# A change to a kernel

A Trainium2 kernel in raw Bass. Each change is traced through the code before it is run; then its result is given, and at the end why.

## The inputs

From the reference program:

~~~python
kernel_name = 'mk_macaron_d1_jaxref_r4_7fba70'
~~~

The reference program's inputs, by name, type and shape:

~~~text
L0_attn_x: float32 [8, 512, 256]
L0_attn_ln1_g: float32 [256]
L0_attn_ln1_b: float32 [256]
L0_attn_ln2_g: float32 [256]
L0_attn_ln2_b: float32 [256]
L0_attn_time_decay: float32 [256]
L0_attn_time_first: float32 [256]
L0_attn_tm_k: float32 [1, 1, 256]
L0_attn_tm_v: float32 [1, 1, 256]
L0_attn_tm_r: float32 [1, 1, 256]
L0_attn_Wk: float32 [256, 256]
L0_attn_Wv: float32 [256, 256]
L0_attn_Wr: float32 [256, 256]
L0_attn_Wo: float32 [256, 256]
L0_attn_cm_k: float32 [1, 1, 256]
L0_attn_cm_r: float32 [1, 1, 256]
L0_attn_Wck: float32 [1024, 256]
L0_attn_Wcr: float32 [256, 256]
L0_attn_Wcv: float32 [256, 1024]
L0_ffn_W: float32 [32, 256, 256]
L0_ffn_b: float32 [32, 256]
L0_ffn_ids: int32 [8]
L0_ffn_weights: float32 [8]
~~~

## The kernel

This version passes the check below. Parts that the changes do not touch are left out, as marked.

~~~python
from contextlib import ExitStack
import concourse.bass as bass
from concourse import mybir
ALU = mybir.AluOpType
ACT = mybir.ActivationFunctionType
F32 = mybir.dt.float32
F32R = mybir.dt.float32r
P = 128
EPS = 1e-5
NEG = -1e38
VECTORS = ["ln1_g", "ln1_b", "ln2_g", "ln2_b", "time_decay", "time_first", "tm_k", "tm_v", "tm_r", "cm_k", "cm_r"]
def build(nc, x, ffn_w, ffn_b, ids, gates, vectors, wk, wv, wr, wo, wcr, wck, wcv, out):
    B, T, C = x.shape
    HID = wck.shape[1]
    K = ids.shape[0]
    N_ADAPTERS = ffn_w.shape[0]
    CH = C // P
    NT = T // P
# ... lines 19 to 24 stand in the diff
        def sb(name, shape, dt=F32):
            return ctx.enter_context(nc.sbuf_tensor(name, shape, dt))
        def sem(name):
            return ctx.enter_context(nc.semaphore(name))
        ident = sb("ident", [P, P])
        vec = sb("vec", [P, len(VECTORS), CH])
        V = {n: vec[:, i, :] for i, n in enumerate(VECTORS)}
        decay = sb("decay", [P, CH])
        nhalf = sb("nhalf", [P, NT])
        minus = sb("minus", [P, NT])
        eps = sb("eps", [P, NT])
# ... lines 36 to 45 left out
        wk_sb, wv_sb, wr_sb, wo_sb, wcr_sb = (sb(n, [P, CH, C]) for n in ("wk_sb", "wv_sb", "wr_sb", "wo_sb", "wcr_sb"))
        wck_hi = sb("wck_hi", [P, CH, HID], F32R)
        wck_lo = sb("wck_lo", [P, CH, HID], F32R)
        wcv_hi = sb("wcv_hi", [P, HB, C], F32R)
        wcv_lo = sb("wcv_lo", [P, HB, C], F32R)
        x1 = [sb(f"x1_{i}", [P, NT, C]) for i in range(2)]
        xs = [sb(f"xs_{i}", [P, NT, C]) for i in range(2)]
        norm_x = sb("norm_x", [P, NT, C])
# ... lines 54 to 57 left out
        kinds = ("x", "x1", "xa", "x2")
        bn = {k: sb(f"bn_{k}", [P, NT, 6]) for k in kinds}
        mv = {k: sb(f"mv_{k}", [P, NT, 2]) for k in kinds}
        negm = {k: sb(f"negm_{k}", [P, NT]) for k in kinds}
        vare = {k: sb(f"vare_{k}", [P, NT]) for k in kinds}
        rstd = {k: sb(f"rstd_{k}", [P, NT]) for k in kinds}
        both = sb("both", [P, NT])
        rboth = sb("rboth", [P, NT])
        ffn_in = sb("ffn_in", [P, CH, T])
        h1 = sb("h1", [P, CH, PAD])
        h2 = sb("h2", [P, CH, PAD])
        dr = sb("dr", [P, CH, T])
        dcr = sb("dcr", [P, CH, T])
        xk = sb("xk", [P, CH, T])
# ... lines 72 to 79 stand in the diff
        rwkv = sb("rwkv", [P, CH, T])
        xck = rwkv
        work = sb("work", [P, 9 * CH * PAD])
        pp, aa, bb, z2, z, eb_v, eb_s, e_s, e_v = (
            work[:, i * CH * PAD:(i + 1) * CH * PAD].rearrange("p (h t) -> p h t", h=CH) for i in range(9))
        sel = work[:, 0:K * CH * C].rearrange("p (k h o) -> p k h o", k=K, h=CH)
        at = K * CH * C
        wck_raw = work[:, at:at + CH * HID].rearrange("p (h o) -> p h o", h=CH)
        at += CH * HID
        wcv_raw = work[:, at:at + HB * C].rearrange("p (h o) -> p h o", h=HB)
        assert at + HB * C <= 9 * CH * PAD
        k_ps = ctx.enter_context(nc.psum_tensor("k_ps", [P, CH, T], F32))
        v_ps = ctx.enter_context(nc.psum_tensor("v_ps", [P, CH, T], F32))
        ring = [ctx.enter_context(nc.psum_tensor(f"ring{i}", [P, T], F32)) for i in range(4)]
        s_const, s_vec, s_small, s_ids, s_sel, s_pads = (sem(n) for n in ("s_const", "s_vec", "s_small", "s_ids", "s_sel", "s_pads"))
        s_wload = {n: sem(f"s_load_{n}") for n in ("wk", "wv", "wr", "wo", "wcr", "wck", "wcv")}
        s_decay, s_decay_neg, s_decay_rows, s_gates = (sem(n) for n in ("s_decay", "s_decay_neg", "s_decay_rows", "s_gates"))
        s_gate_rows, s_bias_ps, s_bias, s_ffn_acc = (sem(n) for n in ("s_gate_rows", "s_bias_ps", "s_bias", "s_ffn_acc"))
        s_wo, s_wcv_half, s_wck_hi, s_wcv_hi, s_wlo = (sem(n) for n in ("s_wo", "s_wcv_half", "s_wck_hi", "s_wcv_hi", "s_wlo"))
        x_loaded, stored = sem("x_loaded"), sem("stored")
        bn_done = {k: sem(f"bn_done_{k}") for k in kinds}
        mv_done = {k: sem(f"mv_done_{k}") for k in kinds}
        rs_steps = {k: sem(f"rs_steps_{k}") for k in kinds}
        normed = {k: sem(f"normed_{k}") for k in kinds}
        rs1_steps = sem("rs1_steps")
        xa_done, xb_done, x2b_done, xs_done = (sem(n) for n in ("xa_done", "xb_done", "x2b_done", "xs_done"))
        turned = {k: sem(f"turned_{k}") for k in kinds}
        ffn1_in, ffn2_in, h1_done, h2_done = (sem(n) for n in ("ffn1_in", "ffn2_in", "h1_done", "h2_done"))
        d1_done, d2_done = sem("d1_done"), sem("d2_done")
        xk_done, xv_done, xr_done, xck_done, xcr_done = (sem(n) for n in ("xk_done", "xv_done", "xr_done", "xck_done", "xcr_done"))
        xck_hi_done, xck_lo_done = sem("xck_hi_done"), sem("xck_lo_done")
        y1_ps, y2_ps, o_ps, r_ps, kp_ps, vp_ps, cr_ps, kk_ps, kv_ps = (
# ... lines 112 to 118 stand in the diff
            sem(n) for n in ("bb_done", "ev_done", "aa_done", "t1_done", "t2_done", "t3_done", "den_done"))
# ... lines 120 to 130 stand in the diff
            order = LOW if any(u[0] == stage for u in LOW) else HIGH
            at = [u[0] for u in order].index(stage)
            step = j
            while True:
                at -= 1
                if at < 0:
# ... lines 137 to 152 stand in the diff
                at = len(carriers)
                carriers.append(at)
                if engine is nc.vector:
                    engine.memset(carried[:, at:at + 1], 0.0)
                else:
                    engine.tensor_tensor(carried[:, at:at + 1], nhalf[:, 0:1], nhalf[:, 0:1], ALU.add)
        def tok_dram(a, b):
            return a[b, :, :].rearrange("(t p) c -> p t c", p=P)
        def tok_bank(tile, i):
            return tile[:, i * TB:(i + 1) * TB, :]
        def bank3(bank):
            return bank.rearrange("p (t c) -> p t c", t=TB)
        def steps(eng, step):
            for j in range(LAG):
                step(j, j % 2)
            with eng.Fori(LAG, B - 1, 2) as j:
# ... lines 169 to 174 left out
        def _(sp):
            sp.sem_inc(stored, 16)
            sp.dma_start(ids_row[:, :], ids.rearrange("(a k) -> a k", a=1)).then_inc(s_ids, 16)
            sp.dma_start(x1[0][:, :, :], tok_dram(x, 0)).then_inc(x_loaded, 16)
# ... lines 179 to 183 left out
            def load(j, q):
                if isinstance(j, int) and (j == 0 or j >= B):
# ... lines 186 to 188 left out
                sp.wait_ge(x_loaded, 16 * (j - 1) + 16)
                sp.dma_start(x1[q][:, :, :], tok_dram(x, j)).then_inc(x_loaded, 16)
            def store(b, q):
                if has(b):
                    sp.wait_ge(stored, 16 * b + 16)
                    sp.wait_ge(x3_done, 2 * b + 2 + SEED)
                    sp.dma_start(tok_dram(out, b), xs[q][:, :, :]).then_inc(stored, 16)
            first, end = 3, 7
            for j in range(first):
                load(j, j % 2)
            with sp.Fori(first, end - 1, 2) as j:
                for i in range(2):
                    load(j + i, (first + i) % 2)
                    store(j + i - 3, (first + i - 3) % 2)
# ... lines 203 to 207 left out
        def _(pe):
            def product32(bank, stationary, moving, first, last):
                return nc.tensor.matmul(bank, stationary, moving, start=first, stop=last)
            def product_split(bank, stationary, moving, first, last):
                (sh, sl), (mh, ml) = stationary, moving
                nc.tensor.matmul(bank, sh, mh, start=first, stop=False)
                nc.tensor.matmul(bank, sh, ml, start=False, stop=False)
                return nc.tensor.matmul(bank, sl, mh, start=False, stop=last)
            def turn(stage, kind, tile, b, j):
                for h in range(CH):
                    take_bank(pe, stage, h, j)
                    if h == 0:
                        pe.wait_ge(normed[kind], b + 1)
                    for t in range(NT):
                        last = nc.tensor.transpose(bank_of(stage, h)[:, t * P:(t + 1) * P], tile[:, t, h * P:(h + 1) * P], ident[:, :])
                    last.then_inc(turned[kind], 1)
            def to_tokens(stage, src, w, done, j):
                for i in range(BANKS):
                    take_bank(pe, stage, i, j)
                    for t in range(TB):
                        tok = (i * TB + t) * P
                        for h in range(CH):
                            last = product32(bank_of(stage, i)[:, t * C:(t + 1) * C], src[:, h, tok:tok + P], w[:, h, :],
                                             h == 0, h == CH - 1)
                    last.then_inc(done, 1)
# ... lines 233 to 240 left out
            def front_k(f):
                if isinstance(f, int) and f == 0:
                    pe.wait_ge(s_wload["wk"], 16)
# ... lines 244 to 248 left out
            def front_v(f):
                if isinstance(f, int) and f == 0:
                    pe.wait_ge(s_wload["wv"], 16)
                pe.wait_ge(xv_done, 2 * f + 2)
                for o in range(CH):
                    reused(pe, t1_done, 2 * (f - 1) + o + 1, f)
                    to_channels(v_ps[:, o, :], xv, wv_sb, o).then_inc(vp_ps, 1)
            def front_r(f, j):
                if isinstance(f, int) and f == 0:
                    pe.wait_ge(s_wload["wr"], 16)
                pe.wait_ge(xr_done, 2 * f + 2)
                for o in range(CH):
                    take_bank(pe, "r", o, j)
                    to_channels(bank_of("r", o), dr, wr_sb, o).then_inc(r_ps, 1)
            def channel_keys(e, j):
                if isinstance(e, int) and e == 0 or not isinstance(e, int):
# ... lines 265 to 268 left out
                for n in range(HB):
                    stage, i = f"kk{n // 2 * 2}", n % 2
                    take_bank(pe, stage, i, j)
                    for h in range(CH):
                        last = product_split(bank_of(stage, i), (wck_hi[:, h, n * P:(n + 1) * P], wck_lo[:, h, n * P:(n + 1) * P]),
                                             (xck_hi[:, h, :], xck_lo[:, h, :]), h == 0, h == CH - 1)
                    last.then_inc(kk_ps, 1)
            def channel_values(e, t, j):
                i, tok = t // TB, t * P
                if t == 0:
                    pe.wait_ge(s_wcv_hi, 1)
                    pe.wait_ge(s_wlo, 2)
                if t % TB == 0:
# ... lines 282 to 289 stand in the diff
                if t % TB == TB - 1:
                    last.then_inc(kv_ps, 1)
            def step(j, q):
# ... lines 293 to 306 stand in the diff
                        pe.wait_ge(s_ffn_acc, K)
                    pe.wait_ge(ffn1_in, 2 * f + 2)
                    to_tokens("y1", ffn_in, ffn_t, y1_ps, j)
                if has(m):
                    if isinstance(m, int) and m == 0:
                        pe.wait_ge(s_wo, 1)
# ... lines 313 to 318 stand in the diff
                if has(e):
                    channel_values(e, 3, j)
                if has(m):
                    turn("turn_xa", "xa", norm_att, m, j)
                if has(f):
                    front_k(f)
# ... lines 325 to 335 stand in the diff
            act.dma_start(gate_col[:, :], gates.rearrange("(k a) -> k a", a=1)).then_inc(s_small, 16)
            act.dma_start(gates_bc[:, :], gates.rearrange("(a k) -> a k", a=1).broadcast_to([P, K])).then_inc(s_gates, 16)
            act.dma_start(vec[:, :, :], vectors).then_inc(s_vec, 16)
            for n, dst, src in (("wr", wr_sb, wr), ("wk", wk_sb, wk), ("wv", wv_sb, wv), ("wo", wo_sb, wo), ("wcr", wcr_sb, wcr),
                                ("wck", wck_raw, wck), ("wcv", wcv_raw, wcv)):
                act.dma_start(dst[:, :, :], src.rearrange("(h p) o -> p h o", p=P)).then_inc(s_wload[n], 16)
            act.wait_ge(s_vec, 16)
            nc.scalar.activation(decay[:, :], V["time_decay"], ACT.Exp).then_inc(s_decay, 1)
            def evac(kind, dst, done, b):
                for h in range(CH):
                    act.wait_ge(turned[kind], 2 * b + h + 1)
                    nc.scalar.activation(dst[:, h, :], bank_of(f"turn_{kind}", h), ACT.Copy).then_inc(done, 1)
            def evac_affine(kind, dst, done, g, off, b):
                for h in range(CH):
# ... lines 350 to 373 stand in the diff
                    nc.scalar.activation(pos[:, h, 0:T], src[:, h, 0:T], ACT.Relu).then_inc(mid, 1)
                    nc.scalar.activation(neg[:, h, 0:T], src[:, h, 0:T], ACT.Relu, scale=-1.0).then_inc(mid, 1)
                for h in range(CH):
                    act.wait_ge(mid, 4 * m + 2 * h + 2)
                    nc.scalar.activation(pos[:, h, 0:T], pos[:, h, 0:T], ACT.Exp, scale=-1.0)
# ... lines 379 to 387 stand in the diff
                        act.wait_ge(den_done, 2 * m + h + 1)
                        nc.scalar.activation(eb_v[:, h, 0:T], e_v[:, h, 0:T], ACT.Ln).then_inc(ln_done, 1)
# ... lines 390 to 413 stand in the diff
                        nc.scalar.activation(thr[:, h, :], bank_of("r", h), ACT.Tanh, scale=0.5).then_inc(thr_done, 1)
            steps(act, step)
        @block.vector
        def _(dve):
            dve.sem_inc(x3_done, SEED)
            dve.wait_ge(s_decay, 1)
            nc.vector.tensor_scalar(decay[:, :], decay[:, :], -1.0, None, ALU.mult).then_inc(s_decay_neg, 1)
            dve.wait_ge(s_small, 16 * (K + 1))
            dve.wait_ge(s_const, 2)
            nc.vector.tensor_scalar(gate_rows[:, :], gate_rows[:, :], gate_col[:, 0:1], 0.5, ALU.mult, ALU.mult).then_inc(s_gate_rows, 1)
            dve.wait_ge(s_gates, 16)
            nc.vector.tensor_scalar(gates_bc[:, :], gates_bc[:, :], 0.5, None, ALU.mult).then_inc(s_gates, 1)
            def stats(kind, tile, b):
                for t in range(NT):
                    last = nc.vector.bn_stats(bn[kind][:, t, :], tile[:, t, :])
                last.then_inc(bn_done[kind], 1)
                dve.wait_ge(bn_done[kind], b + 1)
                own_wait(nc.vector, b)
                for t in range(NT):
                    last = nc.vector.bn_aggr(mv[kind][:, t, :], bn[kind][:, t, :])
                last.then_inc(mv_done[kind], 1)
            def ffn_weights():
                dve.wait_ge(s_gates, 17)
                dve.wait_ge(s_sel, 16 * K)
                for k in range(K):
                    g = gates_bc[:, k:k + 1]
                    if k == 0:
                        nc.vector.tensor_scalar(ffn_t[:, :, :], sel[:, 0, :, :], g, None, ALU.mult).then_inc(s_ffn_acc, 1)
                    else:
                        dve.wait_ge(s_ffn_acc, k)
                        nc.vector.scalar_tensor_tensor(ffn_t[:, :, :], sel[:, k, :, :], g, ffn_t[:, :, :], ALU.mult, ALU.add).then_inc(s_ffn_acc, 1)
                dve.wait_ge(s_bias_ps, 1)
                nc.vector.tensor_copy(bias_bc[:, :], k_ps[:, 0, 0:C]).then_inc(s_bias, 1)
            def other_weights():
                dve.wait_ge(s_wload["wo"], 16)
                nc.vector.tensor_scalar(wo_sb[:, :, :], wo_sb[:, :, :], 0.5, None, ALU.mult).then_inc(s_wo, 1)
                dve.wait_ge(s_wload["wck"], 16)
                nc.vector.tensor_copy(wck_hi[:, :, :], wck_raw).then_inc(s_wck_hi, 1)
                dve.wait_ge(s_wload["wcv"], 16)
                nc.vector.tensor_scalar(wcv_raw, wcv_raw, 0.5, None, ALU.mult).then_inc(s_wcv_half, 1)
                dve.wait_ge(s_wck_hi, 1)
                nc.vector.tensor_tensor(wck_lo[:, :, :], wck_raw, wck_hi[:, :, :].bitcast(F32), ALU.subtract).then_inc(s_wlo, 1)
# ... lines 456 to 458 left out
                nc.vector.tensor_tensor(wcv_lo[:, :, :], wcv_raw, wcv_hi[:, :, :].bitcast(F32), ALU.subtract).then_inc(s_wlo, 1)
# ... lines 460 to 462 left out
                nc.vector.memset(bb[:, :, 0:1], 0.0).then_inc(s_pads, 1)
            def wkv_exponents(m):
                for h in range(CH):
                    dve.wait_ge(kp_ps, 2 * m + h + 1)
                    nc.vector.tensor_tensor_scan(pp[:, h, 1:PAD], decay[:, h:h + 1].to_broadcast([P, T]), k_ps[:, h, :],
                                                 NEG, ALU.add, ALU.max).then_inc(pp_done, 1)
                for h in range(CH):
                    dve.wait_ge(pp_done, 2 * m + h + 1)
                    nc.vector.scalar_tensor_tensor(z2[:, h, 0:T], pp[:, h, 0:T], decay[:, h:h + 1], k_ps[:, h, :],
                                                   ALU.add, ALU.subtract).then_inc(z2_done, 1)
# ... lines 473 to 478 stand in the diff
                    nc.vector.tensor_tensor_scan(bb[:, h, 1:PAD], eb_s[:, h, 0:T], eb_v[:, h, 0:T], 0.0, ALU.mult, ALU.add).then_inc(bb_done, 1)
                    dve.wait_ge(vp_ps, 2 * m + h + 1)
                    nc.vector.tensor_tensor(z2[:, h, 0:T], eb_v[:, h, 0:T], v_ps[:, h, :], ALU.mult).then_inc(ev_done, 1)
# ... lines 482 to 490 stand in the diff
                    nc.vector.tensor_tensor(e_v[:, h, 0:T], e_v[:, h, 0:T], eb_v[:, h, 0:T], ALU.add).then_inc(den_done, 1)
            def wkv_numerator(m):
                for h in range(CH):
                    dve.wait_ge(t2_done, 2 * m + h + 1)
                    dve.wait_ge(t1_done, 2 * m + h + 1)
                    nc.vector.tensor_tensor(z[:, h, 0:T], z[:, h, 0:T], z2[:, h, 0:T], ALU.add).then_inc(num_done, 1)
            def wkv_reciprocal(m):
                for h in range(CH):
                    dve.wait_ge(dr0_done, 2 * m + h + 1)
                    nc.vector.scalar_tensor_tensor(eb_s[:, h, 0:T], eb_s[:, h, 0:T], 2.0, eb_v[:, h, 0:T], ALU.subtract, ALU.mult,
                                                   reverse0=True).then_inc(rec_done, 1)
            def wkv_quotient(m):
                for h in range(CH):
                    dve.wait_ge(rec_done, 2 * m + h + 1)
                    dve.wait_ge(num_done, 2 * m + h + 1)
                    nc.vector.tensor_tensor(z[:, h, 0:T], z[:, h, 0:T], eb_s[:, h, 0:T], ALU.mult).then_inc(y_done, 1)
            def wkv_gate(m):
                for h in range(CH):
# ... lines 509 to 518 stand in the diff
                nc.vector.scalar_tensor_tensor(tok_bank(thc, i), tok_bank(thc, i), 1.0, bank3(bank_of("kv", i)), ALU.add, ALU.mult).then_inc(kvs_done, 1)
                dve.wait_ge(kvs_done, 2 * e + i + 1)
                dve.wait_ge(xs_done, e + 1)
                nc.vector.tensor_tensor(tok_bank(xs[q], i), tok_bank(xs[q], i), tok_bank(thc, i), ALU.add).then_inc(x2_done, 1)
            def mix(dst, d, h, prev, m, done):
                for c in range(CH):
                    nc.vector.scalar_tensor_tensor(dst[:, c, :], d[:, c, :], V[m][:, c:c + 1], h[:, c, prev:prev + T],
                                                   ALU.mult, ALU.add).then_inc(done, 1)
            def difference(dst, h, ready, b, done):
                for c in range(CH):
# ... lines 529 to 565 stand in the diff
                        dve.wait_ge(xb_done, f + 1)
                        nc.vector.tensor_tensor(tok_bank(x1[q], i), tok_bank(x1[q], i), bank3(bank_of("y1", i)), ALU.add).then_inc(x1_done, 1)
                    dve.wait_ge(x1_done, 2 * f + 2)
                    stats("x1", x1[q], f)
                if has(m):
                    for i in range(BANKS):
                        dve.wait_ge(o_ps, 2 * m + i + 1)
                        dve.wait_ge(xa_done, m + 1)
                        nc.vector.tensor_tensor(tok_bank(xa, i), tok_bank(xa, i), bank3(bank_of("o", i)), ALU.add).then_inc(xa2_done, 1)
                    dve.wait_ge(xa2_done, 2 * m + 2)
                    stats("xa", xa, m)
# ... lines 577 to 582 stand in the diff
                if has(e):
                    value_sum(e, 1, q)
                    dve.wait_ge(x2_done, 2 * e + 2)
                    stats("x2", xs[q], e)
                if has(f):
                    mix(xv, dr, h1, 0, "tm_v", xv_done)
                if has(m):
                    difference(dcr, h2, h2_done, m, d2_done)
                    mix(xck, dcr, h2, 0, "cm_k", xck_done)
                if has(f):
                    wkv_exponents(f)
# ... lines 594 to 599 stand in the diff
                        dve.wait_ge(x2b_done, e + 1)
                        nc.vector.tensor_tensor(tok_bank(xs[q], i), tok_bank(xs[q], i), bank3(bank_of("y2", i)), ALU.add).then_inc(x3_done, 1)
            steps(dve, step)
        @block.gpsimd
        def _(pool):
            nc.gpsimd.memset(ident[:, :], 0.0).then_inc(s_const, 1)
            nc.gpsimd.memset(gate_rows[:, :], 1.0).then_inc(s_const, 1)
            pool.wait_ge(s_const, 1)
            nc.gpsimd.affine_select(out=ident[:, :], in_=ident[:, :], compare_op=ALU.not_equal, fill=1.0, base=0,
                                    pattern=[[-1, P]], channel_multiplier=1).then_inc(s_const, 1)
            nc.gpsimd.memset(nhalf[:, :], -0.5)
# ... lines 611 to 617 left out
            def inverse_std(kind, b):
                pool.wait_ge(mv_done[kind], b + 1)
                nc.gpsimd.tensor_tensor(vare[kind][:, :], mv[kind][:, :, 1], eps[:, :], ALU.add).then_inc(rs_steps[kind], 1)
                nc.gpsimd.tensor_tensor(negm[kind][:, :], mv[kind][:, :, 0], minus[:, :], ALU.mult).then_inc(rs_steps[kind], 1)
                pool.wait_ge(rs_steps[kind], 3 * b + 1)
                nc.gpsimd.tensor_tensor(rstd[kind][:, :], vare[kind][:, :], nhalf[:, :], ALU.pow).then_inc(rs_steps[kind], 1)
                pool.wait_ge(rs_steps[kind], 3 * b + 3)
                own_wait(nc.gpsimd, b)
            def double_inverse_std(f):
                k, c = "x1", 4 * f
                pool.wait_ge(mv_done[k], f + 1)
                nc.gpsimd.tensor_tensor(both[:, :], mv[k][:, :, 1], one_eps[:, :], ALU.mult).then_inc(rs_steps[k], 1)
                nc.gpsimd.tensor_tensor(negm[k][:, :], mv[k][:, :, 0], minus[:, :], ALU.mult).then_inc(rs_steps[k], 1)
# ... lines 631 to 635 left out
                own_wait(nc.gpsimd, f)
            def single_inverse_std(f):
                nc.gpsimd.tensor_tensor(vare["x1"][:, :], mv["x1"][:, :, 1], eps[:, :], ALU.add).then_inc(rs1_steps, 1)
                pool.wait_ge(rs1_steps, 2 * f + 1)
                nc.gpsimd.tensor_tensor(rstd["x1"][:, :], vare["x1"][:, :], nhalf[:, :], ALU.pow).then_inc(rs1_steps, 1)
                pool.wait_ge(rs1_steps, 2 * f + 2)
                own_wait(nc.gpsimd, f)
            def centre_scale(dst, src, kind, scale, done):
                for t in range(NT):
                    last = nc.gpsimd.tensor_scalar(dst[:, t, :], src[:, t, :], negm[kind][:, t:t + 1], scale[:, t:t + 1], ALU.add, ALU.mult)
                last.then_inc(done, 1)
# ... lines 647 to 657 stand in the diff
                        pool.wait_ge(e_done, 2 * m + h + 1)
                        pool.wait_ge(ev_done, 2 * m + h + 1)
                        nc.gpsimd.tensor_tensor(eb_v[:, h, 0:T], e_s[:, h, 0:T], bb[:, h, 0:T], ALU.mult).then_inc(t3_done, 1)
# ... lines 661 to 666 stand in the diff
                    pool.wait_ge(normed["x"], f + 1)
                    add_bias(x1[q][:, :, :], xb_done)
                if has(m):
                    for h in range(CH):
                        pool.wait_ge(r0_done, 2 * m + h + 1)
                        nc.gpsimd.tensor_tensor(eb_s[:, h, 0:T], e_v[:, h, 0:T], eb_v[:, h, 0:T], ALU.mult).then_inc(dr0_done, 1)
                if has(f):
                    double_inverse_std(f)
                    centre_scale(norm_att, x1[q], "x1", rboth, normed["x1"])
                if has(m):
                    inverse_std("xa", m)
                    if has(f):
                        pool.wait_ge(turned["x1"], 2 * f + 2)
                        own_wait(nc.gpsimd, f)
                    centre_scale(norm_att, xa, "xa", rstd["xa"], normed["xa"])
                    if not (isinstance(m, int) and m < 2):
                        pool.wait_ge(stored, 16 * (m - 1) + 16)
                    nc.gpsimd.tensor_tensor(xs[1 - q][:, :, :], x1[1 - q][:, :, :], xa[:, :, :], ALU.add).then_inc(xs_done, 1)
                if has(e):
                    inverse_std("x2", e)
                    centre_scale(norm_x2, xs[q], "x2", rstd["x2"], normed["x2"])
                if has(m):
                    for h in range(CH):
                        pool.wait_ge(xck_hi_done, 2 * m + h + 1)
                        nc.gpsimd.tensor_tensor(xck_lo[:, h, :], xck[:, h, :], xck_hi[:, h, :].bitcast(F32), ALU.subtract).then_inc(xck_lo_done, 1)
                if has(e):
                    pool.wait_ge(normed["x2"], e + 1)
                    add_bias(xs[q][:, :, :], x2b_done)
# ... lines 695 to 700 stand in the diff
    import numpy as _np
    import concourse.bacc as _bacc
    from concourse import mybir as _mybir
    from concourse.bass_utils import run_bass_kernel_spmd as _run
    def given(name):
        return _np.asarray(inputs[name])
    def turned(name):
        return given(name).T
    laid = {
        "x": given("L0_attn_x"),
        "ffn_w": given("L0_ffn_W").transpose(0, 2, 1),
# ... lines 712 to 715 left out
        "wk": turned("L0_attn_Wk"), "wv": turned("L0_attn_Wv"), "wr": turned("L0_attn_Wr"), "wo": turned("L0_attn_Wo"),
        "wcr": turned("L0_attn_Wcr"), "wck": turned("L0_attn_Wck"), "wcv": turned("L0_attn_Wcv"),
# ... lines 718 to 729 left out
~~~

## The check

Each version is built for the chip and then run in the instruction-level simulator with its race detector on. The run must end, and the outputs must be finite and agree with the reference within bounds. A version can fail by a data race, a semaphore race, a deadlock, NaN or inf, wrong values, a read of memory that it has not written, or a refusal by the build. The simulator fills memory that was never written with NaN and refuses most reads of bytes that still belong to an earlier tile.

## Change 1, to the kernel above

~~~diff
--- before.py
+++ after.py
@@ -19,6 +19,9 @@
     HB = HID // P
     BANKS = 2
     TB = NT // BANKS
+    KK_BUFS = 4
+    ACT_HIGHS = (0, 2, 4)
+    POOL_RESTS = (1, 3, 5)
     LAG = 2
     PAD = T + 1
     with ExitStack() as ctx:
@@ -72,8 +75,7 @@
         xv = sb("xv", [P, CH, T])
         xck_hi = sb("xck_hi", [P, CH, T], F32R)
         xck_lo = sb("xck_lo", [P, CH, T], F32R)
-        kk_relu = sb("kk_relu", [P, 2, T])
-        kk_sq = sb("kk_sq", [P, 2, T])
+        kk = sb("kk", [P, KK_BUFS, T])
         kk_hi = sb("kk_hi", [P, HB, T], F32R)
         kk_lo = sb("kk_lo", [P, HB, T], F32R)
         thr = sb("thr", [P, CH, T])
@@ -112,7 +114,9 @@
             sem(n) for n in ("y1_ps", "y2_ps", "o_ps", "r_ps", "kp_ps", "vp_ps", "cr_ps", "kk_ps", "kv_ps"))
         x1_done, xa2_done, kvs_done, x2_done, x3_done = (sem(n) for n in ("x1_done", "xa2_done", "kvs_done", "x2_done", "x3_done"))
         thr_done, thc_done = sem("thr_done"), sem("thc_done")
-        relu_done, sq_done, kkhi_done, kklo_done = (sem(n) for n in ("relu_done", "sq_done", "kkhi_done", "kklo_done"))
+        relu_done, sq_done = sem("relu_done"), sem("sq_done")
+        high_act, high_dve = sem("high_act"), sem("high_dve")
+        rest_pool, rest_dve = sem("rest_pool"), sem("rest_dve")
         pp_done, z2_done, z_done, rect2, rect, eb_done, e_done = (
             sem(n) for n in ("pp_done", "z2_done", "z_done", "rect2", "rect", "eb_done", "e_done"))
         bb_done, ev_done, aa_done, t1_done, t2_done, t3_done, den_done = (
@@ -120,11 +124,15 @@
         ln_done, r0_done, dr0_done, rec_done, num_done, y_done, rwkv_done = (
             sem(n) for n in ("ln_done", "r0_done", "dr0_done", "rec_done", "num_done", "y_done", "rwkv_done"))
         SEED = 2
-        LOW = [("kk0", -2, relu_done, HB, 0), ("kk4", -2, relu_done, HB, 4), ("cr", -2, thc_done, 2, 0), ("turn_x", 0, ffn1_in, 2, 0),
-               ("y1", 0, x1_done, 2, 0), ("o", -1, xa2_done, 2, 0), ("turn_x1", 0, h1_done, 2, 0), ("turn_xa", -1, h2_done, 2, 0),
-               ("r", 0, thr_done, 2, 0)]
-        HIGH = [("kk2", -2, relu_done, HB, 2), ("kk6", -2, relu_done, HB, 6), ("kv", -2, kvs_done, 2, 0),
-                ("turn_x2", -2, ffn2_in, 2, 0), ("y2", -2, x3_done, 2, SEED)]
+        def pair(s, seed=0):
+            return lambda b, i: (s, seed + 2 * b + i + 1)
+        def keys_read(n):
+            return lambda b, i: (relu_done, HB * b + n + i + 1)
+        LOW = [("kk0", -2, keys_read(0)), ("kk4", -2, keys_read(4)), ("turn_x", 0, pair(ffn1_in)), ("y1", 0, pair(x1_done)),
+               ("o", -1, pair(xa2_done)), ("cr", -2, pair(thc_done)), ("turn_x1", 0, pair(h1_done)), ("turn_xa", -1, pair(h2_done)),
+               ("r", 0, pair(thr_done))]
+        HIGH = [("kk2", -2, keys_read(2)), ("kk6", -2, keys_read(6)), ("kv", -2, pair(kvs_done)), ("turn_x2", -2, pair(ffn2_in)),
+                ("y2", -2, pair(x3_done, SEED))]
         def bank_of(stage, i):
             return ring[i if any(u[0] == stage for u in LOW) else 2 + i][:, :]
         def take_bank(pe, stage, i, j):
@@ -137,16 +145,25 @@
                     at, step = len(order) - 1, step - 1
                     if isinstance(step, int) and step < 0:
                         return
-                _, rel, reader, per, first = order[at]
+                _, rel, last_read = order[at]
                 b = step + rel
                 if not isinstance(b, int) or 0 <= b < B:
-                    pe.wait_ge(reader, b * per + first + i + 1)
+                    pe.wait_ge(*last_read(b, i))
                     return
         def reused(eng, s, count, b):
             if not isinstance(b, int) or b > 0:
                 eng.wait_ge(s, count)
         def has(b):
             return not isinstance(b, int) or 0 <= b < B
+        def high_done(b, n):
+            mine = [i for i in range(HB) if (i in ACT_HIGHS) == (n in ACT_HIGHS)]
+            return (high_act if n in ACT_HIGHS else high_dve), len(mine) * b + mine.index(n) + 1
+        def rest_done(b, n):
+            mine = [i for i in range(HB) if (i in POOL_RESTS) == (n in POOL_RESTS)]
+            return (rest_pool if n in POOL_RESTS else rest_dve), len(mine) * b + mine.index(n) + 1
+        def key_rest(engine, eng, b, n):
+            eng.wait_ge(*high_done(b, n))
+            engine.tensor_tensor(kk_lo[:, n, :], kk[:, n % KK_BUFS, :], kk_hi[:, n, :].bitcast(F32), ALU.subtract).then_inc(rest_done(b, n)[0], 1)
         carriers = []
         def own_wait(engine, b):
             if not isinstance(b, int):
@@ -282,8 +299,8 @@
                     take_bank(pe, "kv", i, j)
                 for n in range(HB):
                     if t == 0:
-                        pe.wait_ge(kkhi_done, HB * e + n + 1)
-                        pe.wait_ge(kklo_done, HB * e + n + 1)
+                        pe.wait_ge(*high_done(e, n))
+                        pe.wait_ge(*rest_done(e, n))
                     last = product_split(bank_of("kv", i)[:, t % TB * C:(t % TB + 1) * C],
                                          (kk_hi[:, n, tok:tok + P], kk_lo[:, n, tok:tok + P]),
                                          (wcv_hi[:, n, :], wcv_lo[:, n, :]), n == 0, n == HB - 1)
@@ -293,14 +310,10 @@
                 f, m, e = j, j - 1, j - 2
                 if has(e):
                     channel_keys(e, j)
-                    if isinstance(e, int) and e == 0 or not isinstance(e, int):
-                        pe.wait_ge(s_wload["wcr"], 16)
-                    pe.wait_ge(xcr_done, 2 * e + 2)
-                    to_tokens("cr", dcr, wcr_sb, cr_ps, j)
+                if has(f):
+                    turn("turn_x", "x", norm_x, f, j)
+                if has(e):
                     channel_values(e, 0, j)
-                if has(f):
-                    turn("turn_x", "x", norm_x, f, j)
-                if has(e):
                     channel_values(e, 1, j)
                 if has(f):
                     if isinstance(f, int) and f == 0:
@@ -313,6 +326,10 @@
                     pe.wait_ge(rwkv_done, 2 * m + 2)
                     to_tokens("o", rwkv, wo_sb, o_ps, j)
                 if has(e):
+                    if not isinstance(e, int) or e == 0:
+                        pe.wait_ge(s_wload["wcr"], 16)
+                    pe.wait_ge(xcr_done, 2 * e + 2)
+                    to_tokens("cr", dcr, wcr_sb, cr_ps, j)
                     channel_values(e, 2, j)
                 if has(f):
                     turn("turn_x1", "x1", norm_att, f, j)
@@ -325,11 +342,10 @@
                     front_v(f)
                 if has(e):
                     turn("turn_x2", "x2", norm_x2, e, j)
-                if has(f):
-                    front_r(f, j)
-                if has(e):
                     pe.wait_ge(ffn2_in, 2 * e + 2)
                     to_tokens("y2", ffn_in, ffn_t, y2_ps, j)
+                if has(f):
+                    front_r(f, j)
             steps(pe, step)
         @block.scalar
         def _(act):
@@ -350,24 +366,17 @@
                     act.wait_ge(turned[kind], 2 * b + h + 1)
                     nc.scalar.activation(dst[:, h, 1:PAD], bank_of(f"turn_{kind}", h), ACT.Identity,
                                          scale=V[g][:, h:h + 1], bias=V[off][:, h:h + 1]).then_inc(done, 1)
-            def channel_key(b, stage_of):
-                for n, what in stage_of:
-                    stage, i = f"kk{n // 2 * 2}", n % 2
-                    c = HB * b + n
-                    if what == "relu":
-                        act.wait_ge(kk_ps, c + 1)
-                        nc.scalar.activation(kk_relu[:, i, :], bank_of(stage, i), ACT.Relu).then_inc(relu_done, 1)
-                    elif what == "square":
-                        if n > 1:
-                            act.wait_ge(kklo_done, c - 1)
-                        act.wait_ge(relu_done, c + 1)
-                        nc.scalar.activation(kk_sq[:, i, :], kk_relu[:, i, :], ACT.Square).then_inc(sq_done, 1)
-                    else:
-                        act.wait_ge(sq_done, c + 1)
-                        nc.scalar.activation(kk_hi[:, n, :], kk_sq[:, i, :], ACT.Copy).then_inc(kkhi_done, 1)
-            KEYS = [(n, "relu") for n in range(1)]
-            for n in range(HB):
-                KEYS += ([(n + 1, "relu")] if n + 1 < HB else []) + [(n, "square")] + [(n, "high")]
+            def key_relu(b, n):
+                if n >= KK_BUFS:
+                    act.wait_ge(*rest_done(b, n - KK_BUFS))
+                act.wait_ge(kk_ps, HB * b + n + 1)
+                nc.scalar.activation(kk[:, n % KK_BUFS, :], bank_of(f"kk{n // 2 * 2}", n % 2), ACT.Relu).then_inc(relu_done, 1)
+            def key_square(b, n):
+                act.wait_ge(relu_done, HB * b + n + 1)
+                nc.scalar.activation(kk[:, n % KK_BUFS, :], kk[:, n % KK_BUFS, :], ACT.Square).then_inc(sq_done, 1)
+            def key_high(b, n):
+                act.wait_ge(sq_done, HB * b + n + 1)
+                nc.scalar.activation(kk_hi[:, n, :], kk[:, n % KK_BUFS, :], ACT.Copy).then_inc(high_act, 1)
             def exp_pair(m, src, ready, pos, neg, mid, done):
                 for h in range(CH):
                     act.wait_ge(ready, 2 * m + h + 1)
@@ -379,9 +388,14 @@
                     nc.scalar.activation(neg[:, h, 0:T], neg[:, h, 0:T], ACT.Exp, scale=-1.0).then_inc(done, 1)
             def step(j, q):
                 f, m, e = j, j - 1, j - 2
-                cut = 10
-                if has(e):
-                    channel_key(e, KEYS[:cut])
+                if has(e):
+                    key_relu(e, 0)
+                    for n in range(HB):
+                        if n + 1 < HB:
+                            key_relu(e, n + 1)
+                        key_square(e, n)
+                        if n in ACT_HIGHS:
+                            key_high(e, n)
                 if has(m):
                     act.preload_act_table_set("natural_log_exp_and_others")
                     for h in range(CH):
@@ -390,24 +404,23 @@
                     for h in range(CH):
                         act.wait_ge(ln_done, 2 * m + h + 1)
                         nc.scalar.activation(eb_v[:, h, 0:T], eb_v[:, h, 0:T], ACT.Exp, scale=-1.0).then_inc(r0_done, 1)
-                if has(e):
-                    channel_key(e, KEYS[cut:])
+                if has(f):
+                    evac("x", ffn_in, ffn1_in, f)
+                if has(e):
                     for i in range(BANKS):
                         act.wait_ge(cr_ps, 2 * e + i + 1)
                         nc.scalar.activation(tok_bank(thc, i), bank3(bank_of("cr", i)), ACT.Tanh, scale=0.5).then_inc(thc_done, 1)
                 if has(f):
-                    evac("x", ffn_in, ffn1_in, f)
                     evac_affine("x1", h1, h1_done, "ln1_g", "ln1_b", f)
                 if has(m):
                     evac_affine("xa", h2, h2_done, "ln2_g", "ln2_b", m)
                     for h in range(CH):
                         act.wait_ge(xck_done, 2 * m + h + 1)
                         nc.scalar.activation(xck_hi[:, h, :], xck[:, h, :], ACT.Copy).then_inc(xck_hi_done, 1)
+                if has(e):
+                    evac("x2", ffn_in, ffn2_in, e)
                 if has(f):
                     exp_pair(f, z2, z2_done, eb_v, eb_s, rect2, eb_done)
-                if has(e):
-                    evac("x2", ffn_in, ffn2_in, e)
-                if has(f):
                     exp_pair(f, z, z_done, e_s, e_v, rect, e_done)
                     for h in range(CH):
                         act.wait_ge(r_ps, 2 * f + h + 1)
@@ -473,6 +486,10 @@
                 for h in range(CH):
                     nc.vector.scalar_tensor_tensor(z[:, h, 0:T], k_ps[:, h, :], V["time_first"][:, h:h + 1], pp[:, h, 0:T],
                                                    ALU.add, ALU.subtract).then_inc(z_done, 1)
+            def wkv_terms(m):
+                for h in range(CH):
+                    dve.wait_ge(e_done, 2 * m + h + 1)
+                    nc.vector.tensor_tensor(z[:, h, 0:T], e_v[:, h, 0:T], v_ps[:, h, :], ALU.mult).then_inc(t1_done, 1)
             def wkv_states(m):
                 for h in range(CH):
                     dve.wait_ge(eb_done, 2 * m + h + 1)
@@ -482,9 +499,6 @@
                 for h in range(CH):
                     dve.wait_ge(ev_done, 2 * m + h + 1)
                     nc.vector.tensor_tensor_scan(aa[:, h, 1:PAD], eb_s[:, h, 0:T], z2[:, h, 0:T], 0.0, ALU.mult, ALU.add).then_inc(aa_done, 1)
-                for h in range(CH):
-                    dve.wait_ge(e_done, 2 * m + h + 1)
-                    nc.vector.tensor_tensor(z[:, h, 0:T], e_v[:, h, 0:T], v_ps[:, h, :], ALU.mult).then_inc(t1_done, 1)
             def wkv_denominator(m):
                 for h in range(CH):
                     dve.wait_ge(t3_done, 2 * m + h + 1)
@@ -509,10 +523,9 @@
                     dve.wait_ge(y_done, 2 * m + h + 1)
                     dve.wait_ge(thr_done, 2 * m + h + 1)
                     nc.vector.scalar_tensor_tensor(rwkv[:, h, :], thr[:, h, :], 1.0, z[:, h, 0:T], ALU.add, ALU.mult).then_inc(rwkv_done, 1)
-            def key_rests(e, blocks):
-                for n in blocks:
-                    dve.wait_ge(kkhi_done, HB * e + n + 1)
-                    nc.vector.tensor_tensor(kk_lo[:, n, :], kk_sq[:, n % 2, :], kk_hi[:, n, :].bitcast(F32), ALU.subtract).then_inc(kklo_done, 1)
+            def key_high(e, n):
+                dve.wait_ge(sq_done, HB * e + n + 1)
+                nc.vector.tensor_copy(kk_hi[:, n, :], kk[:, n % KK_BUFS, :]).then_inc(high_dve, 1)
             def value_sum(e, i, q):
                 dve.wait_ge(kv_ps, 2 * e + i + 1)
                 dve.wait_ge(thc_done, 2 * e + i + 1)
@@ -529,37 +542,39 @@
                     dve.wait_ge(ready, 2 * b + c + 1)
                     nc.vector.tensor_tensor(dst[:, c, :], h[:, c, 1:PAD], h[:, c, 0:T], ALU.subtract).then_inc(done, 1)
                 dve.wait_ge(done, 2 * b + 2)
+            def stats_x(b, q):
+                dve.wait_ge(x_loaded, 16 * b + 16)
+                stats("x", x1[q], b)
             def step(j, q):
                 f, m, e = j, j - 1, j - 2
-                if has(f):
-                    dve.wait_ge(x_loaded, 16 * f + 16)
-                    stats("x", x1[q], f)
                 if isinstance(j, int) and j == 0:
+                    stats_x(f, q)
                     ffn_weights()
                 if has(m):
                     wkv_states(m)
                 if has(e):
-                    key_rests(e, [0, 1])
+                    key_high(e, 1)
+                    key_rest(nc.vector, dve, e, 0)
+                if has(m):
+                    wkv_terms(m)
+                if has(e):
+                    key_high(e, 3)
+                    key_rest(nc.vector, dve, e, 2)
                 if has(m):
                     wkv_denominator(m)
                 if has(e):
-                    key_rests(e, [2, 3])
+                    key_high(e, 5)
+                    key_rest(nc.vector, dve, e, 4)
                 if has(m):
                     wkv_numerator(m)
                 if has(e):
-                    key_rests(e, [4, 5])
+                    for n in (6, 7):
+                        key_high(e, n)
+                        key_rest(nc.vector, dve, e, n)
                 if has(m):
                     wkv_reciprocal(m)
-                if has(e):
-                    key_rests(e, [6])
-                if has(m):
                     wkv_quotient(m)
-                if has(e):
-                    key_rests(e, [7])
-                if has(m):
                     wkv_gate(m)
-                if has(e):
-                    value_sum(e, 0, q)
                 if has(f):
                     for i in range(BANKS):
                         dve.wait_ge(y1_ps, 2 * f + i + 1)
@@ -577,6 +592,8 @@
                 if isinstance(j, int) and j == 0:
                     other_weights()
                     dve.wait_ge(s_pads, 1)
+                if has(e):
+                    value_sum(e, 0, q)
                 if has(f):
                     difference(dr, h1, h1_done, f, d1_done)
                     mix(xk, dr, h1, 0, "tm_k", xk_done)
@@ -594,6 +611,9 @@
                     mix(dr, dr, h1, 0, "tm_r", xr_done)
                 if has(m):
                     mix(dcr, dcr, h2, 0, "cm_r", xcr_done)
+                if has(j + 1):
+                    dve.wait_ge(normed["x"], f + 1)
+                    stats_x(j + 1, 1 - q)
                 if has(e):
                     for i in range(BANKS):
                         dve.wait_ge(y2_ps, 2 * e + i + 1)
@@ -647,11 +667,16 @@
             def add_bias(tile, done):
                 last = nc.gpsimd.tensor_tensor(tile, tile, bias_bc[:, :].rearrange("p (a c) -> p a c", a=1).broadcast_to([P, NT, C]), ALU.add)
                 last.then_inc(done, 1)
+            def norm_x_of(b, q):
+                inverse_std("x", b)
+                if not (isinstance(b, int) and b == 0):
+                    pool.wait_ge(turned["x"], 2 * b)
+                    own_wait(nc.gpsimd, b)
+                centre_scale(norm_x, x1[q], "x", rstd["x"], normed["x"])
             def step(j, q):
                 f, m, e = j, j - 1, j - 2
-                if has(f):
-                    inverse_std("x", f)
-                    centre_scale(norm_x, x1[q], "x", rstd["x"], normed["x"])
+                if isinstance(j, int) and j == 0:
+                    norm_x_of(f, q)
                 if has(m):
                     for h in range(CH):
                         pool.wait_ge(bb_done, 2 * m + h + 1)
@@ -661,6 +686,9 @@
                     for h in range(CH):
                         pool.wait_ge(aa_done, 2 * m + h + 1)
                         nc.gpsimd.tensor_tensor(z2[:, h, 0:T], e_s[:, h, 0:T], aa[:, h, 0:T], ALU.mult).then_inc(t2_done, 1)
+                if has(e):
+                    for n in POOL_RESTS:
+                        key_rest(nc.gpsimd, pool, e, n)
                 if has(f):
                     if isinstance(f, int) and f == 0:
                         pool.wait_ge(s_bias, 1)
@@ -695,6 +723,8 @@
                 if has(f):
                     single_inverse_std(f)
                     centre_scale(xa, x1[q], "x1", rstd["x1"], xa_done)
+                if has(j + 1):
+                    norm_x_of(j + 1, 1 - q)
             steps(pool, step)
 _INS = ["x", "ffn_w", "ffn_b", "ids", "gates", "vectors", "wk", "wv", "wr", "wo", "wcr", "wck", "wcv"]
 def kernel(**inputs):
~~~

### Trace

1. Hunks in order.
- Constants: `KK_BUFS = 4`, `ACT_HIGHS`, `POOL_RESTS`.
- SBUF: `kk_relu` and `kk_sq` (two slots each) become one `kk` of four slots, the same bytes.
- Semaphores: `kkhi_done`/`kklo_done` become `high_act`, `high_dve`, `rest_pool`, `rest_dve`.
- PSUM ring lists: entries carry a lambda, and `cr` moves behind `o`.
- Helpers: `high_done`, `rest_done`, `key_rest`.
- TensorE: `turn_x` comes before the values, `cr` after `o`, `y2` before `front_r`.
- ScalarE: key chain rewritten, `evac("x")` earlier, `evac("x2")` before both `exp_pair` calls.
- VectorE: highs 1,3,5,6,7 and rests 0,2,4,6,7; `wkv_terms` split out; `value_sum(e,0)` later; `stats_x(j+1, 1-q)` near the end of a step.
- GpSimd: rests 1,3,5; `norm_x_of(j+1, 1-q)` at the end of a step.

2. Key counts, with HB = 8 (stages kk0 to kk6). For b=0, `high_done(0,7)` is (`high_dve`, 5) and for b=1, n=1 it is (`high_dve`, 6). VectorE issues highs 1,3,5,6,7, the order of `mine`. Rests on VectorE are 0,2,4,6,7, so n=4 gives 3; on GpSimd n=5 gives 3. Each semaphore has one incrementing engine. The counts agree.

3. Can the key chain lock? ScalarE issues relu0, relu1, square0, high0, relu2, square1, relu3, square2, high2, relu4. Relu4 waits for rest 0, which VectorE issues after high 1, needing `sq_done` 2; square1 is already issued. Relu5 waits for GpSimd's rest 1, which needs high 1 only. Relu6 waits for rest 2, behind high 3, which needs square3; square3 precedes relu6. Relu7 waits for GpSimd's rest 3, which needs high 3. High 5 needs square5, issued after relu6. No cycle. GpSimd first does the t3 and t2 products, fed by `wkv_states`, which VectorE issues before its first key work.

4. Are the four `kk` slots reused safely over batches? Relu n=0 of b+1 overwrites slot 0, last used by n=4 of b, with no direct wait. TensorE waited for every rest of b at `t == 0`, later incremented `turned["x2"]`, and `evac("x2")` waited for that in the same step. The new relu follows on ScalarE. The overwrite of `kk_hi` is ordered through the new `kk_ps`, since TensorE matmuls complete in program order by the Trainium skill's "TensorE: Matmul & The Clock Gate". `bitcast(F32)` operands are SBUF only, so GpSimd may take them.

5. Ring order. Low stages on TensorE: kk0, kk4, turn_x, y1, o, cr, turn_x1, turn_xa, r. That is the list. High: kk2, kk6, kv, turn_x2, y2, also the list. `keys_read(4)(0,1)` gives 6, the relu of n=5. `pair(x3_done, SEED)(0,0)` gives 3, matching the seed of 2. The banks close.

6. Moved reads. `ffn_in`: `evac("x2")` waits for `turned["x2"]`, behind y1's matmuls; the next `evac("x")` waits for a turn behind y2. `dcr`: cr is read later, but both `value_sum` calls wait for `thc_done`, hence for `cr_ps`, before `difference(dcr, ...)`. `thc`: the next Tanh follows `cr_ps`, whose bank take waits, where `o` has a batch, for `xa2_done` on VectorE, behind the earlier `kvs_done` and `x2_done`. `dr`: `front_r` is later, but VectorE meets `y1_ps` of the next step before rewriting `dr`. `wkv_terms` writes `z` after `e_done`, and `v_ps` is covered by the `vp_ps` wait in `wkv_states`.

7. `x2` on ScalarE ahead of the exponent pairs: `turned["x2"]` follows `front_v`, which needs `xv_done` and the previous `t1_done`. Neither needs this step's exponent pair. `front_r` now follows y2, and y2 needs `ffn2_in`, issued by ScalarE earlier. No cycle.

8. The look-ahead at a middle step, j=3. VectorE waits `normed["x"]` ≥ 4, then `x_loaded` ≥ 80 for batch 4. Load 4 reuses x1[0], whose previous content, batch 2, is last read by GpSimd's `xs` sum for m=2 in step 3, ahead of the look-ahead. That sum waits `stored` ≥ 32: seed plus store 0, whose `x3_done` comes from step 2. It can proceed. The exact load waits are in omitted lines. `norm_x_of(4)` waits `turned["x"]` ≥ 8, given by step 3's turn.

9. The last trips. Does anything stop the look-ahead at the end of the input? The guard is `if has(j + 1)`, and `has` is `not isinstance(b, int) or 0 <= b < B`. Inside `with eng.Fori(LAG, B - 1, 2) as j` the index is not an int, so the guard is always true there.

10. Which steps does the loop cover? It starts at 2, advances by 2, and each trip must handle j and j+1. The queue for loads shows the convention: `first, end = 3, 7`, `Fori(first, end - 1, 2)`, body `load(j + i, ...)` for i in 0,1, covering 3 to 6. By that pattern `Fori(LAG, B - 1, 2)` covers LAG to B-1 when B is even. The loads run dynamically to 6, so B is at least 7. The loop body is in omitted lines; at B = 8, trips j = 2, 4, 6 cover steps 2 to 7. At B = 7 the loop would stop at step 5.

11. Take B = 8, step 7 inside the loop. Before the change the largest demand was f = 7, `x_loaded` ≥ 128, met by eight loads of 16. After it, `stats_x(8, ...)` waits `x_loaded` ≥ 144. `load` returns for an int j ≥ B, so no ninth load exists. VectorE stops there. The y2 sums of step 7 sit behind that wait, so `x3_done` for that batch never comes, and its store waits too. GpSimd stops in `norm_x_of(8)` at `mv_done["x"]` ≥ 9. Nothing else increments `x_loaded` in the printed lines.

12. Remaining places. `stats_x` rewrites `mv["x"]` after `normed["x"]`, so GpSimd has read it. `norm_x_of` waits for the turn before rewriting `norm_x`. `rstd` and `negm` are rewritten after the existing `normed["x"]` wait before `add_bias`. The added `own_wait` calls take more columns of `carried`, whose width is in omitted lines and cannot be judged.

13. Weighing. Keys, banks and moved reads close. The one open fault is the look-ahead guard, which is inert under a dynamic index; it hangs at B = 8. An even batch fits the loop bounds and the load queue's hand-set end of 7 best. The forecast is a hang in the loop's last step, with the parity of B as the remaining doubt.

Verdict before the run: it deadlocks (chance of passing: 36 in 100).

### Result

The version deadlocked.

~~~text
DeadlockException: Deadlock detected!
simulate(): machine quiescent with 51 timeline(s) still parked — deadlock:
  core 0 I-1148: parked on SemWait { wait: SyncWait { sync_type: semaphore, id: 179, ant_name: Some("x3_done"), wait_mode: sem_ge_imm, wait_value: Some(13), wait_reg: None }, receive_overhead_ns: 29 }
  core 0 I-1167: parked on DeviceA
~~~

## Trying a fix

Step 11 found this. `x3_done` 13 is TensorE's `pair(x3_done, SEED)(5, 0)`, the bank take for kk2 in step 8. VectorE is held ahead of those y2 sums in step 7, at `stats_x(8)`. A repair must make step 7's index an int. The message's second entry is cut.

~~~diff
--- before.py
+++ after.py
@@ -180,4 +180,13 @@
         def bank3(bank):
             return bank.rearrange("p (t c) -> p t c", t=TB)
+        def steps_ahead(eng, step):
+            split = LAG + (B - 1 - LAG) // 2 * 2
+            for j in range(LAG):
+                step(j, j % 2)
+            with eng.Fori(LAG, split - 1, 2) as j:
+                for i in range(2):
+                    step(j + i, (LAG + i) % 2)
+            for j in range(split, B + LAG):
+                step(j, j % 2)
         def steps(eng, step):
             for j in range(LAG):
@@ -620,5 +629,5 @@
                         dve.wait_ge(x2b_done, e + 1)
                         nc.vector.tensor_tensor(tok_bank(xs[q], i), tok_bank(xs[q], i), bank3(bank_of("y2", i)), ALU.add).then_inc(x3_done, 1)
-            steps(dve, step)
+            steps_ahead(dve, step)
         @block.gpsimd
         def _(pool):
@@ -726,5 +735,5 @@
                 if has(j + 1):
                     norm_x_of(j + 1, 1 - q)
-            steps(pool, step)
+            steps_ahead(pool, step)
 _INS = ["x", "ffn_w", "ffn_b", "ids", "gates", "vectors", "wk", "wv", "wr", "wo", "wcr", "wck", "wcv"]
 def kernel(**inputs):
~~~

With B = 8, `split` is 6: VectorE and GpSimd loop over steps 2 to 5 and unroll 6 to 9, so `has(8)` is false in step 7 and no ninth load is awaited. Counts stay absolute, and two dynamic steps are still traced, so `carried` needs no further columns. The risks are a duty of `own_wait` that unrolled steps 6 and 7 lack, something in the left-out loop body, and a race the hang hid. A pass is likely. Chance of passing: 77 in 100.

The patched version passed the check.

The pass confirms that a static step 7 frees the ring. An int index in step 7 is one repair, not the only one, as the try had it: any change that keeps the loop's last step from waiting for a ninth load removes this wait. The patch cures the fault and keeps the look-ahead at every step that has a next batch. It gives up one looped trip on VectorE and GpSimd, where steps 6 and 7 are now unrolled. The body of `steps_ahead` and its tail to `B + LAG` follow a guess at left-out lines, which the pass supports. The patched version was not run on a chip.

## Why change 1 failed

The rule comes from the code: a guard written for ints says nothing about a loop value. `has` returns true for every index that is not an int, so the last looped step may ask only for what is really incremented. Before the change that step asked for its own batch, `x_loaded` ≥ 16 * f + 16, which is at most 128 and met by eight loads.

A chip would hang too: the Trainium skill's "Debugging Trainium Hangs" lists unsatisfiable waits as a cause. The chip case is not run.

The trace in hindsight. The forecast of a hang was right. Steps 9 and 11 decided it. The parity of B, which steps 10 and 13 left open, is settled by the result: the immediate wait places step 8 in the unrolled tail, and the stop in step 7 fits only B = 8. Step 12 left the width of `carried` open; the patched version passed with the added `own_wait` calls, so the width suffices there. The load waits of step 8, also resting on left-out lines, held up in that run. The key chain and moved reads of steps 2 to 7 remain unchanged in the patched version.

To carry over. When work for batch j + 1 is pulled into a step that also runs inside a dynamic loop, test the guard with the loop's own index type, and compare the last trip's wait values with the total number of increments.
